# A change to a kernel

A Trainium2 kernel in raw Bass. Each change is traced through the code before it is run; then its result is given, and at the end why.

## The inputs

From the reference program:

~~~python
kernel_name = 'mk_xattn_seq_d2_seqx_r4_954af4'
~~~

The reference program's inputs, by name, type and shape:

~~~text
x: float32 [16, 256, 512]
ctx_2048: float32 [16, 256, 512]
mask_1x1xSxS2_fc1: float32 [1, 1, 256, 256]
mask_Bx1xSxS2_ff1: float32 [16, 1, 256, 256]
L0_xattn_ln1_s: float32 [512]
L0_xattn_ln1_b: float32 [512]
L0_xattn_w_qkv: float32 [512, 1536]
L0_xattn_b_qkv: float32 [1536]
L0_xattn_w_ao: float32 [512, 512]
L0_xattn_b_ao: float32 [512]
L0_xattn_ln2_s: float32 [512]
L0_xattn_ln2_b: float32 [512]
L0_xattn_w_q: float32 [512, 512]
L0_xattn_b_q: float32 [512]
L0_xattn_w_kv: float32 [512, 1024]
L0_xattn_b_kv: float32 [1024]
L0_xattn_w_co: float32 [512, 512]
L0_xattn_b_co: float32 [512]
L0_xattn_ln3_s: float32 [512]
L0_xattn_ln3_b: float32 [512]
L0_xattn_w1: float32 [512, 2048]
L0_xattn_b1: float32 [2048]
L0_xattn_w2: float32 [2048, 512]
L0_xattn_b2: float32 [512]
L1_xattn_ln1_w: float32 [512]
L1_xattn_ln1_b: float32 [512]
L1_xattn_ln2_w: float32 [512]
L1_xattn_ln2_b: float32 [512]
L1_xattn_maa_x: float32 [512]
L1_xattn_maa_w: float32 [512]
L1_xattn_maa_k: float32 [512]
L1_xattn_maa_v: float32 [512]
L1_xattn_maa_r: float32 [512]
L1_xattn_maa_g: float32 [512]
L1_xattn_maa_w1: float32 [512, 160]
L1_xattn_maa_w2: float32 [5, 32, 512]
L1_xattn_time_decay: float32 [512]
L1_xattn_decay_w1: float32 [512, 64]
L1_xattn_decay_w2: float32 [64, 512]
L1_xattn_faaaa: float32 [32, 16, 1]
L1_xattn_Wr: float32 [512, 512]
L1_xattn_Wk: float32 [512, 512]
L1_xattn_Wv: float32 [512, 512]
L1_xattn_Wg: float32 [512, 512]
L1_xattn_Wo: float32 [512, 512]
L1_xattn_gn_w: float32 [512]
L1_xattn_gn_b: float32 [512]
L1_xattn_fmaa_k: float32 [512]
L1_xattn_fmaa_r: float32 [512]
L1_xattn_fWk: float32 [512, 512]
L1_xattn_fWr: float32 [512, 512]
L1_xattn_fWv: float32 [512, 512]
~~~

## The kernel

This version passes the check below. Parts that the changes do not touch are left out, as marked.

~~~python
from contextlib import ExitStack
import concourse.bass as bass
import numpy as np
from concourse import mybir
F32 = mybir.dt.float32
F32R = mybir.dt.float32r
ALU = mybir.AluOpType
ACT = mybir.ActivationFunctionType
AX = mybir.AxisListType.X
P = 128
B, T, C = 16, 256, 512
KC = C // P
TC = T // P
NH, HD = 16, 32
HPC = P // HD
# ... lines 16 to 18 left out
DM, NMIX = 32, 5
# ... lines 20 to 33 left out
class Units:
    def __init__(self, uses):
        self.uses = uses
        self.at = {name: i for i, (name, _, _) in enumerate(uses)}
        self.per = {}
        self.order = {}
        for name, _, reader in uses:
            self.per[reader] = self.per.get(reader, 0) + 1
            self.order[name] = self.per[reader]
    def filled(self, it, name):
        return it * len(self.uses) + (self.at[name] + 1)
    def emptied(self, it, name):
        per = self.per[self.reader(name)]
        return it * per + (per + self.order[name])
    def emptied_last(self, it, name):
        return it * self.per[self.reader(name)] + self.order[name]
    def reader(self, name):
        return self.uses[self.at[name]][2]
    def unit(self, name):
        return self.uses[self.at[name]][1]
    def before(self, it, name):
        here = self.at[name]
        same = [u for u in self.uses if u[1] == self.unit(name)]
        k = same.index(self.uses[here])
        last = same[k - 1]
        per = self.per[last[2]]
        return last[2], it * per + (self.order[last[0]] + (per if k else 0))
def col(cols, name, c):
    return cols[:, COL_AT[name] + c:COL_AT[name] + c + 1]
def layernorm_stats(nc, x, stats, mv, ve):
    for tc in range(TC):
        nc.vector.bn_stats(stats[:, tc, :], x[:, tc, :])
    nc.vector.drain()
    for tc in range(TC):
        nc.vector.bn_aggr(mv[:, tc, :], stats[:, tc, :])
    nc.vector.drain()
    return nc.vector.tensor_scalar(ve[:, :], mv[:, :, 1], EPS, None, ALU.add)
def layernorm_apply(nc, x, mv, rstd, xhat):
    for tc in range(TC):
# ... lines 73 to 128 stand in the diff
        stats = sb("stats", P, TC, 6)
        mv = sb("mv", P, TC, 2)
        ve = sb("ve", P, TC)
        rstd = sb("rstd", P, TC)
        row_out = sb("row_out", P, C)
        ps = ctx.enter_context(nc.psum_tensor(tag + "ps", [P, 4, 512], F32))
        ps_s = ctx.enter_context(nc.psum_tensor(tag + "ps_s", [P, 2, TC, T], F32))
        ps_t = ctx.enter_context(nc.psum_tensor(tag + "ps_t", [P, 2, TC, T], F32))
        row_loaded, x_loaded, xb_loaded = sem("row_loaded"), sem("x_loaded"), sem("xb_loaded")
        enc_loaded, mask_loaded, out_stored = sem("enc_loaded"), sem("mask_loaded"), sem("out_stored")
        mask_released = sem("mask_released")
# ... lines 140 to 151 stand in the diff
        else:
            self_d = d["mask_self"].rearrange("a o (c p) n -> p (a o c) n", p=P)
        def head(k, h):
            return k * NH + (h + 1)
        def behind(k, n, lag):
# ... lines 157 to 162 stand in the diff
            with engine.Fori(1, B - 1) as k:
                body(k, ("attn", "lag", "front"))
            body(B - 1, ("attn", "lag"))
            body(B, ("lag",))
        with nc.Block() as block:
            @block.sync
            def _(sp):
                sp.sem_inc(out_stored, 16)
                if cross:
# ... lines 172 to 184 stand in the diff
                        sp.dma_start(enc[:, :, :], enc_d[k]).then_inc(enc_loaded, 16)
                def load_mask(k):
                    if cross:
                        sp.wait_ge(mask_released, k)
                        sp.dma_start(mask_in[:, :, :], mask_d[k]).then_inc(mask_loaded, 16)
                def load_xb(k):
                    if not first(k):
                        sp.wait_ge(emptied["dve"], units.emptied(k + 1, "out1"))
                    sp.dma_start(xb[:, :, :], x_d[k]).then_inc(xb_loaded, 16)
# ... lines 194 to 214 stand in the diff
                def body(k, parts):
                    for n in range(NH):
                        if n == 1 and "lag" in parts:
                            pool.wait_ge(xb_loaded, 16 * k)
                            nc.gpsimd.tensor_tensor(xb[:, :, :], xb[:, :, :],
                                                    row_out[:, :].unsqueeze(1).to_broadcast([P, TC, C]),
                                                    ALU.add).then_inc(xb_ready, 1)
                        kk, h = behind(k, n, 1)
                        if ("lag" if n < 1 else "attn") in parts:
                            pool.wait_ge(rsum_ready, head(kk, h))
# ... lines 225 to 231 stand in the diff
                iterations(pool, body)
# ... lines 233 to 263 stand in the diff
                            act.wait_ge(t_ready, head(k, n))
                            for tc in range(TC):
                                op = nc.scalar.activation(prob[:, n % 4, tc, :], t[:, n % 2, tc, :], ACT.Exp,
                                                          bias=tmin[:, n, tc:tc + 1], scale=-1.0,
                                                          accum_out=psums[:, n, tc:tc + 1])
                            op.then_inc(exp_done, 1)
                        kk, h = behind(k, n, LT)
                        if ("lag" if n < LT else "attn") in parts:
                            act.wait_ge(pt_filled, head(kk, h))
                            g = h // HPC
                            if not first(kk) or g >= 2:
# ... lines 275 to 290 stand in the diff
                    nc.vector.tensor_copy(mask[:, :, :], mask_in[:, :, :])
                    nc.vector.tensor_scalar(mneg[:, :, :], mask_in[:, :, :], -10000.0, 10000.0, ALU.mult, ALU.add)
                    nc.vector.drain()
# ... lines 294 to 299 stand in the diff
                    for n in range(NH):
                        if "attn" in parts:
                            dve.wait_ge(s_filled, head(k, n))
                            if not first(k) or n >= 2:
                                dve.wait_ge(exp_done, head(k, n - 2))
                            nc.vector.scalar_tensor_tensor(t[:, n % 2, :, :], ps_s[:, n % 2, :, :], -SCALE,
                                                           mask[:, :, :], ALU.mult, ALU.mult).then_inc(s_read, 1)
                            nc.vector.drain()
                            for tc in range(TC):
                                s = t[:, n % 2, tc, :]
                                op = nc.vector.tensor_tensor_reduce(
                                    out=s, in0=s, in1=mneg[:, tc, :], scale=1.0, scalar=3.0e38,
                                    op0=ALU.add, op1=ALU.min, accum_out=tmin[:, n, tc:tc + 1])
                            op.then_inc(t_ready, 1)
                        kk, h = behind(k, n, 1)
# ... lines 315 to 355 stand in the diff
                    what, i = name[:-1], int(name[-1])
                    if what in ("encT", "lnT"):
                        if what == "lnT":
# ... lines 359 to 365 stand in the diff
                                                         src[:, tc, (2 * i + a) * P:(2 * i + a + 1) * P],
# ... lines 367 to 392 stand in the diff
                            pe.wait_ge(emptied["dve"], units.emptied(k + 1, "v1"))
                        pe.wait_ge(pt_copied, head(kk, HPC * i + HPC - 1))
                        for kc in range(TC):
                            for g in range(HPC):
                                h = HPC * i + g
                                op = nc.tensor.matmul(u[HD * g:HD * (g + 1), 0:T], v[:, kc, h * HD:(h + 1) * HD],
                                                      probT[:, h % (2 * HPC), kc, :],
                                                      start=(kc == 0), stop=(kc == TC - 1))
                        op.then_inc(pv_done, 1)
                        pe.wait_ge(pv_done, kk * (NH // HPC) + (i + 1))
                        pe.sem_inc(filled, 1)
                        return
                    op.then_inc(filled, 1)
# ... lines 406 to 420 stand in the diff
                            pe.wait_ge(prob_ready, head(kk, h))
                            if not first(kk) or h >= 2:
                                pe.wait_ge(pt_copied, head(kk, h - 2))
                            for kc in range(TC):
                                for tc in range(TC):
                                    op = nc.tensor.transpose(ps_t[:, h % 2, kc, tc * P:(tc + 1) * P],
                                                             prob[:, h % 4, tc, kc * P:(kc + 1) * P], w["ident"][:, :])
                            op.then_inc(pt_filled, 1)
                        for name in FILLS.get(n, []):
                            reader, value = units.before(k + 1, name)
                            pe.wait_ge(emptied[reader], value)
                            if PART_OF[name] in parts:
                                fill(k, name)
                            else:
                                nc.tensor.drain()
                                pe.sem_inc(filled, 1)
                iterations(pe, body)
def phase_b(nc, d, w, dsem):
    with ExitStack() as ctx:
        def sb(name, *shape):
            return ctx.enter_context(nc.sbuf_tensor("b_" + name, list(shape), F32))
        def sem(name):
            return ctx.enter_context(nc.semaphore("b_" + name))
        units = Units([("lnT0", 0, "act"), ("lnT1", 1, "act")] +
                      [(f"up{i}", (i + 2) % 6, "act") for i in range(FC // 2)] +
                      [("down0", 6, "dve"), ("down1", 7, "dve")])
        NU = FC // 2
        x_in = sb("x_in", P, TC, C)
        xb = sb("xb", P, TC, C)
        x4 = sb("x4", P, TC, C)
        xhat = sb("xhat", P, TC, C)
        lnT = sb("lnT", P, KC, T)
# ... lines 453 to 456 left out
        mv = sb("mv", P, TC, 2)
        ve = sb("ve", P, TC)
        rstd = sb("rstd", P, TC)
        row_b2 = sb("row_b2", P, C)
        ps = ctx.enter_context(nc.psum_tensor("b_ps", [P, 8, 512], F32))
        row_loaded, x_loaded, x4_stored = sem("row_loaded"), sem("x_loaded"), sem("x4_stored")
        filled = sem("filled")
        emptied = {"act": sem("emptied_act"), "dve": sem("emptied_dve")}
        stats_ready, rstd_ready, xhat_ready = sem("stats_ready"), sem("rstd_ready"), sem("xhat_ready")
        xb_ready, x4_ready = sem("xb_ready"), sem("x4_ready")
        inner_ready, tanh_ready, gelu_ready = sem("inner_ready"), sem("tanh_ready"), sem("gelu_ready")
        x_d = d["x3"].rearrange("b (c p) n -> b p c n", p=P)
        x4_d = d["x4"].rearrange("b (c p) n -> b p c n", p=P)
        with nc.Block() as block:
            @block.sync
            def _(sp):
                sp.sem_inc(x4_stored, 16)
                sp.dma_start(x_in[:, :, :], x_d[0]).then_inc(x_loaded, 16)
                sp.dma_start(row_b2[:, :], d["rows"][ROWS.index("b2")].partition_broadcast(P)).then_inc(row_loaded, 16)
                sp.dma_start(w["w1"][:, :, :], d["w1"].rearrange("(c p) n -> p c n", p=P)).then_inc(dsem["w1"], 16)
                sp.dma_start(w["w2"][:, :, :], d["w2"].rearrange("(c p) n -> p c n", p=P)).then_inc(dsem["w2"], 16)
                for n in WEIGHTS_C:
                    rows = d[n].shape[0]
                    sp.dma_start(w[n][0:rows], d[n]).then_inc(dsem["c"], 16)
                with sp.Fori(0, B - 1) as it:
                    sp.wait_ge(xb_ready, it + 1)
                    sp.dma_start(x_in[:, :, :], x_d[it + 1]).then_inc(x_loaded, 16)
# ... lines 484 to 507 left out
            def _(act):
# ... lines 509 to 511 left out
                with act.Fori(0, B) as it:
                    for a in range(2):
                        name = f"lnT{a}"
                        act.wait_ge(filled, units.filled(it, name))
                        for c in range(2):
                            op = nc.scalar.activation(lnT[:, 2 * a + c, :], halves(name)[:, c, :], ACT.Identity,
                                                      bias=col(w["cols"], "ln3_b", 2 * a + c),
                                                      scale=col(w["cols"], "ln3_s", 2 * a + c))
                        op.then_inc(emptied["act"], 1)
                    for i in range(NU + 1):
                        if i < NU:
# ... lines 523 to 526 left out
                            for c in range(2):
                                bias = col(w["cols"], "b1", 2 * i + c)
# ... lines 529 to 536 left out
            def _(dve):
# ... lines 538 to 556 left out
                def item(it, last):
# ... lines 558 to 562 left out
                    for tc in range(TC):
                        name = f"down{tc}"
                        dve.wait_ge(filled, units.filled(it, name))
                        nc.vector.scalar_tensor_tensor(x4[:, tc, :], ps[:, units.unit(name), :], 0.5, xb[:, tc, :],
                                                       ALU.mult, ALU.add).then_inc(emptied["dve"], 1)
                    nc.vector.drain()
                    dve.sem_inc(x4_ready, 1)
# ... lines 570 to 574 left out
            def _(pe):
                def unit(it, name):
                    reader, value = units.before(it, name)
                    pe.wait_ge(emptied[reader], value)
                    return ps[:, units.unit(name), :]
                with pe.Fori(0, B) as it:
                    pe.wait_ge(xhat_ready, it + 1)
                    for a in range(2):
# ... lines 583 to 588 left out
                        op.then_inc(filled, 1)
                    pe.wait_ge(dsem["w1"], 16)
                    pe.wait_ge(emptied["act"], units.emptied(it, "lnT1"))
                    for i in range(NU):
                        u = unit(it, f"up{i}").rearrange("p (a n) -> p a n", a=2)
                        for a in range(2):
                            at = (2 * i + a) * P
                            for c in range(KC):
                                op = nc.tensor.matmul(u[:, a, :], w["w1"][:, c, at:at + P], lnT[:, c, :],
                                                      start=(c == 0), stop=(c == KC - 1))
                        op.then_inc(filled, 1)
                    pe.wait_ge(dsem["w2"], 16)
                    for tc in range(TC):
# ... lines 602 to 605 left out
                            op = nc.tensor.matmul(u, act2[:, m, tc * P:(tc + 1) * P], w["w2"][:, m, :],
                                                  start=(m == 0), stop=(m == FC - 1))
                        op.then_inc(filled, 1)
def phase_c(nc, d, out, w, dsem):
    STEPS = RS + 2
    MIX = ("w", "k", "r", "v", "g")
    FILLS = {0: [("g", "dve"), ("y", "dve")], 1: [("xaT", "act")], 2: [("t", "act")], 3: [("mw", "dve"), ("mk", "dve")],
# ... lines 613 to 615 left out
    PART_OF = {"g": "wkv", "y": "back", "zT": "back", "o": "back", "xcT": "back", "kk": "back", "rr": "back",
               "kv": "back"}
    order = [f for n in range(STEPS) for f in FILLS.get(n, [])]
    units = Units([(name, i % 2, reader) for i, (name, reader) in enumerate(order)])
    STEP_OF = {name: n for n in FILLS for name, _ in FILLS[n]}
    with ExitStack() as ctx:
        def sb(name, *shape, dtype=F32):
            return ctx.enter_context(nc.sbuf_tensor("c_" + name, list(shape), dtype))
        def sem(name):
            return ctx.enter_context(nc.semaphore("c_" + name))
        x_in = sb("x_in", P, TC, C)
        state1 = sb("state1", P, KC)
# ... lines 628 to 634 stand in the diff
        vh, vl = sb("vh", P, 2, KC, T, dtype=F32R), sb("vl", P, 2, KC, T, dtype=F32R)
        bonusT = sb("bonusT", P, 2, KC, T)
        g2T = sb("g2T", P, 2, KC, T)
        s0 = sb("s0", P, 2, KC, RS)
# ... lines 639 to 641 left out
        x5 = sb("x5", P, TC, C)
# ... lines 643 to 645 left out
        yc, xhat, xk2, kkT = bb, bb, bb, bb
# ... lines 647 to 657 left out
        ps = ctx.enter_context(nc.psum_tensor("c_ps", [P, 2, KC * T], F32))
        spread_loaded, spread_ready = sem("spread_loaded"), sem("spread_ready")
        late_loaded, zeros_ready = sem("late_loaded"), sem("zeros_ready")
        x_loaded, x5_loaded, s0_loaded, out_stored = sem("x_loaded"), sem("x5_loaded"), sem("s0_loaded"), sem("out_stored")
        filled = sem("filled")
        emptied = {"act": sem("emptied_act"), "dve": sem("emptied_dve")}
        stats_ready = {n: sem(n + "_stats_ready") for n in norm}
        rstd_ready = {n: sem(n + "_rstd_ready") for n in norm}
        xhat_ready = {n: sem(n + "_xhat_ready") for n in norm}
        shift_ready, xj_ready, ruk_ready, vh_ready = sem("shift_ready"), sem("xj_ready"), sem("ruk_ready"), sem("vh_ready")
        th_ready, g_used = sem("th_ready"), sem("g_used")
        vb_filled, a_ready, a0_ready, scanned = sem("vb_filled"), sem("a_ready"), sem("a0_ready"), sem("scanned")
        z_ready, summed, acc_read = sem("z_ready"), sem("summed"), sem("acc_read")
        yc_ready, sq_ready, gvar_ready, grstd_ready, zn_ready = (
            sem("yc_ready"), sem("sq_ready"), sem("gvar_ready"), sem("grstd_ready"), sem("zn_ready"))
        shift2_ready, kk_ready, out_ready = sem("shift2_ready"), sem("kk_ready"), sem("out_ready")
# ... lines 674 to 695 left out
        with nc.Block() as block:
# ... lines 697 to 737 left out
            def _(pool):
                nc.gpsimd.memset(tT[:, :, :], 0.0)
                nc.gpsimd.memset(wT[:, :, :, 0:1], 0.0).then_inc(zeros_ready, 1)
                def inverse_deviation(name, count):
                    _, _, ve, rstd = norm[name]
# ... lines 743 to 769 left out
            def _(act):
# ... lines 771 to 775 left out
                def shifted(name, dst, state, scale, bias):
                    nc.scalar.copy(dst[:, :, 0], state[:, :])
                    for c in range(KC):
                        op = nc.scalar.activation(dst[:, c, 1:T + 1], channels(name)[:, c, :], ACT.Identity,
                                                  bias=col(w["cols"], bias, c), scale=col(w["cols"], scale, c))
# ... lines 781 to 876 left out
                            op = nc.vector.scalar_tensor_tensor(x[:, c, :], dst[:, c, :], col(w["cols"], mix, c),
                                                                src[:, c, 1:T + 1], ALU.mult, ALU.add)
# ... lines 879 to 952 left out
                        nc.vector.scalar_tensor_tensor(by_token(gated), by_token(rrt), 1.0, tokens("kv"), ALU.add,
                                                       ALU.mult).then_inc(emptied["dve"], 1)
# ... lines 955 to 998 left out
            def _(pe):
# ... lines 1000 to 1022 left out
                def fill(k, name, other):
# ... lines 1024 to 1076 left out
                    elif name == "xcT":
                        pe.wait_ge(xhat_ready["ln2"], k)
# ... lines 1079 to 1088 left out
                    op.then_inc(filled, 1)
                def body(k, parts, par):
                    for n in range(STEPS):
                        if n < RS and "wkv" in parts:
                            if n == 0:
                                pe.wait_ge(spread_ready, 1)
                                pe.wait_ge(emptied["dve"], units.emptied_last(k + 1, "v"))
# ... lines 1096 to 1110 left out
                        for name, _ in FILLS.get(n, []):
                            reader, value = units.before(k + 1, name)
                            pe.wait_ge(emptied[reader], value)
                            if PART_OF.get(name, "front") in parts:
                                fill(k, name, 1 - par)
                            else:
# ... lines 1117 to 1133 stand in the diff
LATE_C = ("fWr", "fWv")
def build_program(nc, d, out):
# ... lines 1136 to 1152 stand in the diff
def kernel(**inputs):
    import concourse.bacc as bacc
    from concourse.bass_utils import run_bass_kernel_spmd
    g = {k: np.asarray(v) for k, v in inputs.items()}
    L0 = {k[9:]: v for k, v in g.items() if k.startswith("L0_xattn_")}
    L1 = {k[9:]: v for k, v in g.items() if k.startswith("L1_xattn_")}
    vectors = {
        "ln1_s": L0["ln1_s"], "ln1_b": L0["ln1_b"], "b_q": L0["b_qkv"][:C], "b_k": L0["b_qkv"][C:2 * C], "b_v": L0["b_qkv"][2 * C:],
# ... lines 1161 to 1203 left out
~~~

## The check

Each version is built for the chip and then run in the instruction-level simulator with its race detector on. The run must end, and the outputs must be finite and agree with the reference within bounds. A version can fail by a data race, a semaphore race, a deadlock, NaN or inf, wrong values, a read of memory that it has not written, or a refusal by the build. The simulator fills memory that was never written with NaN and refuses most reads of bytes that still belong to an earlier tile. The race detector takes semaphore waits and drains, with what follows from them, as order. Queue order serves between TensorE's matmuls and transposes, except in the row-tile case below; on another engine it does not order a compute instruction's write after an earlier compute instruction's read, whatever the distance. It also counts as data races, when nothing orders them, two engines on one PSUM bank and 32-partition quadrant, reads included; two matmuls from different row tiles of one tiling mode into one bank and quadrant; and two Pool instructions in which different Q7 cores both read or both write the same 16 partitions, the cores being counted from each operand's start partition. A wait on an engine's compute instruction covers its earlier compute instructions. Most reads of SBUF or PSUM bytes last written under another tensor's name are refused, padding included.

## Change 1, to the kernel above

~~~diff
--- before.py
+++ after.py
@@ -73,56 +73,48 @@
         last = nc.vector.tensor_scalar(xhat[:, tc, :], x[:, tc, :], mv[:, tc, 0:1], rstd[:, tc:tc + 1],
                                        ALU.subtract, ALU.mult)
     return last
-def load_attention_weights(sp, d, w, dsem, cross):
-    def load(name, key):
-        sp.dma_start(w[name][:, :, :], d["w_" + name].rearrange("(c p) n -> p c n", p=P)).then_inc(dsem[key], 16)
-    if cross:
-        load("q", "q_x_")
-        load("kv", "kv_x_")
-        load("co", "o_x_")
-    else:
-        sp.dma_start(w["ident"][:, :], d["ident"]).then_inc(dsem["ident"], 16)
-        sp.dma_start(w["cols"][:, :], d["cols"]).then_inc(dsem["cols"], 16)
-        load("qkv", "q_s_")
-        sp.sem_inc(dsem["kv_s_"], 16)
-        load("ao", "o_s_")
 def attention_phase(nc, d, w, dsem, cross):
     tag = "x_" if cross else "s_"
     ln_s, ln_b, b_q, b_k, b_v = ("ln2_s", "ln2_b", "b_qx", "b_kx", "b_vx") if cross else (
         "ln1_s", "ln1_b", "b_q", "b_k", "b_v")
     LT = 3
     FILLS = {0: ["k2", "ctx2"], 1: ["q3"], 2: ["k3"], 4: ["ctx3"], 5: ["v0"], 6: ["v1"], 7: ["out0"],
-             8: ["out1", "ctx0"], 9: ["encT0", "encT1"] if cross else [], 10: ["lnT0", "lnT1"], 11: ["q0"],
-             12: ["k0", "ctx1"], 13: ["q1"], 14: ["k1"], 15: ["q2"]}
+             8: ["out1", "ctx0"] + (["encT0", "encT1"] if cross else []), 9: ["lnT0", "lnT1"], 10: ["q0"],
+             11: ["k0"], 12: ["q1", "ctx1"], 13: ["k1"], 15: ["q2"]}
     PART = {"attn": ("k2", "q3", "k3", "v0", "v1", "ctx0", "ctx1"), "lag": ("ctx2", "ctx3", "out0", "out1"),
             "front": ("encT0", "encT1", "lnT0", "lnT1", "q0", "k0", "q1", "k1", "q2")}
     PART_OF = {name: part for part, names in PART.items() for name in names}
     SHIFT = {"attn": 0, "lag": -1, "front": 1}
-    BY_VECTOR = ("v0", "v1", "out0", "out1")
-    units = Units([(name, i % 4, "dve" if name in BY_VECTOR else "act")
+    units = Units([(name, i % 4, "act" if name in ("lnT0", "lnT1") else "dve")
                    for i, name in enumerate(name for n in range(NH) for name in FILLS.get(n, []))])
     with ExitStack() as ctx:
-        def sb(name, *shape):
-            return ctx.enter_context(nc.sbuf_tensor(tag + name, list(shape), F32))
+        def sb(name, *shape, dtype=F32):
+            return ctx.enter_context(nc.sbuf_tensor(tag + name, list(shape), dtype))
+        def split(name, *shape):
+            return sb(name + "_high", *shape, dtype=F32R), sb(name + "_low", *shape, dtype=F32R)
         def sem(name):
             return ctx.enter_context(nc.semaphore(tag + name))
         x_in = sb("x_in", P, TC, C)
         xb = sb("xb", P, TC, C)
         x_out = sb("x_out", P, TC, C)
-        xhat = sb("xhat", P, TC, C)
         lnT = sb("lnT", P, KC, T)
+        ln_parts = split("ln", P, KC, T)
         enc = sb("enc", P, TC, C) if cross else None
-        srcT = sb("encT", P, KC, T) if cross else lnT
-        qT = sb("qT", P, KC, T)
-        kz = sb("kz", P, NH, T)
+        src_parts = split("enc", P, KC, T) if cross else ln_parts
+        parts_qk = sb("parts_qk", P, 2, 4, 2, T, dtype=F32R)
+        HIGH, LOW = {"q": 1, "k": 2}, {"q": 0, "k": 3}
+        SLOTS = (slice(1, 3), slice(1, 4, 2), slice(0, 3, 2))
+        stack = sb("stack", 3 * HD, 2, HPC, KC, T, dtype=F32R)
         v = sb("v", P, TC, C)
-        ctxT = sb("ctxT", P, KC, T)
+        ctx_parts = split("ctx", P, KC, T)
+        weights = {n: split("w_" + n, P, KC, C) for n in ("q", "k", "v", "o")}
         mask_in = sb("mask_in", P, TC, T)
         mask = sb("mask", P, TC, T)
         mneg = sb("mneg", P, TC, T)
         t = sb("t", P, 2, TC, T)
         prob = sb("prob", P, 4, TC, T)
         probT = sb("probT", P, 2 * HPC, TC, T)
+        stage = probT[:, :, :, :].rearrange("p (s h) c n -> p s (h c n)", s=2)
         tmin = sb("tmin", P, NH, TC)
         psums = sb("psums", P, NH, TC)
         rsums = sb("rsums", P, NH, TC)
@@ -140,12 +132,18 @@
         filled = sem("filled")
         emptied = {"act": sem("emptied_act"), "dve": sem("emptied_dve")}
         stats_ready, rstd_ready, xhat_ready = sem("stats_ready"), sem("rstd_ready"), sem("xhat_ready")
-        xb_ready, out_ready, zeros_ready = sem("xb_ready"), sem("out_ready"), sem("zeros_ready")
+        xb_ready, out_ready = sem("xb_ready"), sem("out_ready")
+        weights_loaded = [sem("weights_loaded_0"), sem("weights_loaded_1")]
+        weight_high, weight_split = sem("weight_high"), sem("weight_split")
+        high_ready, ln_split, qk_split = sem("high_ready"), sem("ln_split"), sem("qk_split")
+        stacked = [sem(f"stacked_{g}") for g in range(HPC)]
         s_filled, s_read, t_ready = sem("s_filled"), sem("s_read"), sem("t_ready")
         exp_done, rsum_ready, prob_ready = sem("exp_done"), sem("rsum_ready"), sem("prob_ready")
         pt_filled, pt_copied, pv_done = sem("pt_filled"), sem("pt_copied"), sem("pv_done")
         x_d = d["x2" if cross else "x"].rearrange("b (c p) n -> b p c n", p=P)
         out_d = d["x3" if cross else "x2"].rearrange("b (c p) n -> b p c n", p=P)
+        qkv_d = [(d["w_kv"], 0), (d["w_kv"], 1)] if cross else [(d["w_qkv"], 1), (d["w_qkv"], 2)]
+        weights_d = [(d["w_q"] if cross else d["w_qkv"], 0)] + qkv_d + [(d["w_co" if cross else "w_ao"], 0)]
         if cross:
             enc_d = d["ctx_2048"].rearrange("b (c p) n -> b p c n", p=P)
             mask_d = d["mask_cross"].rearrange("b o (c p) n -> b p (o c) n", p=P)
@@ -157,6 +155,11 @@
             return (k, n - lag) if n >= lag else (k - 1, n - lag + NH)
         def first(k):
             return isinstance(k, int) and k == 0
+        SPLIT = [name for n in range(NH) for name in FILLS.get(n, []) if name[:-1] in ("q", "k", "ctx", "encT")]
+        QK = [name for name in SPLIT if name[0] in "qk"]
+        LATE = len([name for name in QK if PART_OF[name] == "attn"])
+        def high_done(k, name):
+            return (k + 1) * len(SPLIT) + (SPLIT.index(name) + 1)
         def iterations(engine, body):
             body(-1, ("front",))
             body(0, ("attn", "front"))
@@ -172,13 +175,33 @@
                     sp.dma_start(enc[:, :, :], enc_d[0]).then_inc(enc_loaded, 16)
                     sp.dma_start(mask_in[:, :, :], mask_d[0]).then_inc(mask_loaded, 16)
                 sp.dma_start(x_in[:, :, :], x_d[0]).then_inc(x_loaded, 16)
-                load_attention_weights(sp, d, w, dsem, cross)
                 if not cross:
+                    sp.dma_start(w["ident"][:, :], d["ident"]).then_inc(dsem["ident"], 16)
+                    sp.dma_start(w["cols"][:, :], d["cols"]).then_inc(dsem["cols"], 16)
                     sp.dma_start(mask_in[:, :, :], self_d).then_inc(mask_loaded, 16)
+                for i, (src, third) in enumerate(weights_d):
+                    if i >= 2:
+                        sp.wait_ge(weight_split, i - 1)
+                    sp.dma_start(stage[:, i % 2, :].rearrange("p (c n) -> p c n", c=KC),
+                                 src.rearrange("(c p) n -> p c n", p=P)[:, :, third * C:(third + 1) * C]
+                                 ).then_inc(weights_loaded[i % 2], 16)
                 sp.dma_start(row_out[:, :], d["rows"][ROWS.index("b_co" if cross else "b_ao")].partition_broadcast(P)
                              ).then_inc(row_loaded, 16)
+                def stack_up(split, pair):
+                    sp.wait_ge(qk_split, split)
+                    for g in range(HPC):
+                        for slot, pick in enumerate(SLOTS):
+                            sp.dma_start(
+                                stack[slot * HD:(slot + 1) * HD, :, g, 2 * pair:2 * pair + 2, :]
+                                .rearrange("p s i t -> p s (i t)").bitcast(F32),
+                                parts_qk[g * HD:(g + 1) * HD, pair, pick, :, :]
+                                .rearrange("p s i t -> p s (i t)").bitcast(F32)).then_inc(stacked[g], 16)
+                def first_pair(k):
+                    stack_up((k + 1) * 2 * KC + (QK.index("k1") + 1 - LATE - 2 * KC), 0)
+                def second_pair(k):
+                    stack_up((k + 1) * 2 * KC, 1)
                 def load_front(k):
-                    sp.wait_ge(xhat_ready, k)
+                    sp.wait_ge(filled, units.filled(k - 1, "lnT1"))
                     sp.dma_start(x_in[:, :, :], x_d[k]).then_inc(x_loaded, 16)
                     if cross:
                         sp.wait_ge(filled, units.filled(k - 1, "encT1"))
@@ -194,21 +217,26 @@
                 def store(k):
                     sp.wait_ge(out_ready, k + 1)
                     sp.dma_start(out_d[k], x_out[:, :, :]).then_inc(out_stored, 16)
+                first_pair(0)
                 load_front(1)
+                second_pair(0)
                 load_xb(0)
                 load_mask(1)
+                first_pair(1)
                 with sp.Fori(1, B - 1) as k:
                     load_front(k + 1)
+                    second_pair(k)
                     load_mask(k + 1)
                     load_xb(k)
                     store(k - 1)
+                    first_pair(k + 1)
+                second_pair(B - 1)
                 load_xb(B - 1)
                 store(B - 2)
                 store(B - 1)
                 sp.wait_ge(out_stored, (B + 1) * 16)
             @block.gpsimd
             def _(pool):
-                nc.gpsimd.memset(kz[:, :, :], 0.0).then_inc(zeros_ready, 1)
                 nc.gpsimd.memset(w["neghalf"][:, :], -0.5)
                 nc.gpsimd.drain()
                 pool.wait_ge(row_loaded, 16)
@@ -225,7 +253,7 @@
                             nc.gpsimd.tensor_tensor(prob[:, h % 4, :, :], prob[:, h % 4, :, :],
                                                     rsums[:, h, :].unsqueeze(2).to_broadcast([P, TC, T]),
                                                     ALU.mult).then_inc(prob_ready, 1)
-                        if n == 8 and "front" in parts:
+                        if n == 7 and "front" in parts:
                             pool.wait_ge(stats_ready, k + 2)
                             nc.gpsimd.tensor_tensor(rstd[:, :], ve[:, :], w["neghalf"][:, :],
                                                     ALU.pow).then_inc(rstd_ready, 1)
@@ -233,31 +261,37 @@
             @block.scalar
             def _(act):
                 act.wait_ge(dsem["cols"], 16)
-                act.wait_ge(zeros_ready, 1)
                 act.sem_inc(emptied["act"], units.per["act"])
+                for i, n in enumerate(weights):
+                    act.wait_ge(weights_loaded[i % 2], 16 * (i // 2 + 1))
+                    nc.scalar.copy(weights[n][0][:, :, :].rearrange("p c n -> p (c n)"),
+                                   stage[:, i % 2, :]).then_inc(weight_high, 1)
+                act.wait_ge(weight_split, 4)
                 def move(k, name):
-                    act.wait_ge(filled, units.filled(k + 1, name))
                     u = ps[:, units.unit(name), :]
                     two = u.rearrange("p (a n) -> p a n", a=2)
                     i = int(name[-1])
                     if name[:-1] == "encT":
-                        op = nc.scalar.copy(srcT[:, 2 * i:2 * i + 2, :], two)
+                        act.wait_ge(filled, units.filled(k + 1, name))
+                        nc.scalar.copy(src_parts[0][:, 2 * i:2 * i + 2, :], two).then_inc(high_ready, 1)
                     elif name[:-1] == "lnT":
+                        act.wait_ge(filled, units.filled(k + 1, name))
                         for a in range(2):
-                            op = nc.scalar.activation(lnT[:, 2 * i + a, :], two[:, a, :], ACT.Identity,
-                                                      bias=col(w["cols"], ln_b, 2 * i + a),
-                                                      scale=col(w["cols"], ln_s, 2 * i + a))
-                    elif name[0] == "q":
-                        op = nc.scalar.activation(qT[:, i, :], u[:, 0:T], ACT.Identity, bias=col(w["cols"], b_q, i))
-                    elif name[0] == "k":
-                        for g in range(HPC):
-                            rows = slice(HD * g, HD * (g + 1))
-                            op = nc.scalar.activation(kz[rows, HPC * i + g, :], u[rows, 0:T], ACT.Identity,
-                                                      bias=col(w["cols"], b_k, i)[rows, :])
+                            nc.scalar.activation(lnT[:, 2 * i + a, :], two[:, a, :], ACT.Identity,
+                                                 bias=col(w["cols"], ln_b, 2 * i + a),
+                                                 scale=col(w["cols"], ln_s, 2 * i + a))
+                        nc.scalar.drain()
+                        nc.scalar.copy(ln_parts[0][:, 2 * i:2 * i + 2, :],
+                                       lnT[:, 2 * i:2 * i + 2, :]).then_inc(emptied["act"], 1)
+                    elif name[0] in "qk":
+                        act.wait_ge(filled, units.filled(k + 1, name))
+                        nc.scalar.activation(parts_qk[:, i // 2, HIGH[name[0]], i % 2, :], u[:, 0:T], ACT.Identity,
+                                             bias=col(w["cols"], b_q if name[0] == "q" else b_k, i)
+                                             ).then_inc(high_ready, 1)
                     else:
-                        op = nc.scalar.activation(ctxT[:, i, :], u[:, 0:T], ACT.Identity,
-                                                  bias=col(w["cols"], b_v, i))
-                    op.then_inc(emptied["act"], 1)
+                        act.wait_ge(filled, units.filled(k + 1, name))
+                        nc.scalar.activation(ctx_parts[0][:, i, :], u[:, 0:T], ACT.Identity,
+                                             bias=col(w["cols"], b_v, i)).then_inc(high_ready, 1)
                 def body(k, parts):
                     for n in range(NH):
                         if "attn" in parts:
@@ -275,16 +309,22 @@
                                 act.wait_ge(pv_done, kk * (NH // HPC) + (g - 1))
                             nc.scalar.copy(probT[:, h % (2 * HPC), :, :], ps_t[:, h % 2, :, :]).then_inc(pt_copied, 1)
                         for name in FILLS.get(n, []):
-                            if units.reader(name) == "act":
-                                if PART_OF[name] in parts:
-                                    move(k, name)
-                                else:
-                                    nc.scalar.drain()
-                                    act.sem_inc(emptied["act"], 1)
+                            if name not in SPLIT and units.reader(name) == "dve":
+                                continue
+                            if PART_OF[name] in parts:
+                                move(k, name)
+                            else:
+                                nc.scalar.drain()
+                                act.sem_inc(high_ready if name in SPLIT else emptied["act"], 1)
                 iterations(act, body)
             @block.vector
             def _(dve):
                 dve.sem_inc(emptied["dve"], units.per["dve"])
+                for i, n in enumerate(weights):
+                    dve.wait_ge(weight_high, i + 1)
+                    nc.vector.tensor_tensor(weights[n][1][:, :, :].rearrange("p c n -> p (c n)"), stage[:, i % 2, :],
+                                            weights[n][0][:, :, :].rearrange("p c n -> p (c n)"),
+                                            ALU.subtract).then_inc(weight_split, 1)
                 def take_mask(k):
                     nc.vector.drain()
                     dve.wait_ge(mask_loaded, 16 * k + 16)
@@ -294,6 +334,47 @@
                     dve.sem_inc(mask_released, 1)
                 if not cross:
                     take_mask(0)
+                def move(k, name, parts):
+                    if PART_OF[name] not in parts:
+                        if units.reader(name) == "dve":
+                            nc.vector.drain()
+                            dve.sem_inc(emptied["dve"], 1)
+                        return
+                    i = int(name[-1])
+                    u = ps[:, units.unit(name), :]
+                    if name[:-1] == "lnT":
+                        dve.wait_ge(emptied["act"], units.emptied(k + 1, name))
+                        high, low = [x[:, 2 * i:2 * i + 2, :] for x in ln_parts]
+                        nc.vector.tensor_tensor(low, lnT[:, 2 * i:2 * i + 2, :], high, ALU.subtract).then_inc(ln_split, 1)
+                    elif name[:-1] == "encT":
+                        dve.wait_ge(high_ready, high_done(k, name))
+                        high, low = [x[:, 2 * i:2 * i + 2, :] for x in src_parts]
+                        nc.vector.tensor_tensor(low, u.rearrange("p (a n) -> p a n", a=2), high,
+                                                ALU.subtract).then_inc(emptied["dve"], 1)
+                    elif name[0] == "v":
+                        dve.wait_ge(filled, units.filled(k + 1, name))
+                        nc.vector.tensor_copy(v[:, i, :], u).then_inc(emptied["dve"], 1)
+                    elif name[:-1] == "out":
+                        if i == 0:
+                            dve.wait_ge(xb_ready, k)
+                            dve.wait_ge(out_stored, 16 * k)
+                        dve.wait_ge(filled, units.filled(k + 1, name))
+                        nc.vector.tensor_tensor(x_out[:, i, :], u, xb[:, i, :], ALU.add).then_inc(emptied["dve"], 1)
+                        if i == 1:
+                            nc.vector.drain()
+                            dve.sem_inc(out_ready, 1)
+                    else:
+                        dve.wait_ge(high_ready, high_done(k, name))
+                        if name[:-1] == "ctx":
+                            (high, low), bias = [x[:, i, :] for x in ctx_parts], b_v
+                        else:
+                            high, low = [parts_qk[:, i // 2, x[name[0]], i % 2, :] for x in (HIGH, LOW)]
+                            bias = b_q if name[0] == "q" else b_k
+                        nc.vector.scalar_tensor_tensor(low, u[:, 0:T], col(w["cols"], bias, i), high, ALU.add,
+                                                       ALU.subtract).then_inc(emptied["dve"], 1)
+                        if name in QK:
+                            nc.vector.drain()
+                            dve.sem_inc(qk_split, 1)
                 def body(k, parts):
                     if cross and "attn" in parts:
                         take_mask(k)
@@ -315,41 +396,27 @@
                         if ("lag" if n < 1 else "attn") in parts:
                             dve.wait_ge(exp_done, head(kk, h))
                             nc.vector.reciprocal(rsums[:, h, :], psums[:, h, :]).then_inc(rsum_ready, 1)
-                        if n == 7 and "front" in parts:
+                        if n == 6 and "front" in parts:
                             dve.wait_ge(x_loaded, 16 * k + 32)
                             layernorm_stats(nc, x_in, stats, mv, ve).then_inc(stats_ready, 1)
-                        if n == 9 and "front" in parts:
+                        if n == 8 and "front" in parts:
                             dve.wait_ge(rstd_ready, k + 2)
-                            layernorm_apply(nc, x_in, mv, rstd, xhat).then_inc(xhat_ready, 1)
+                            layernorm_apply(nc, x_in, mv, rstd, x_in).then_inc(xhat_ready, 1)
                         for name in FILLS.get(n - 1, []):
-                            if units.reader(name) != "dve":
-                                continue
-                            if PART_OF[name] not in parts:
-                                nc.vector.drain()
-                                dve.sem_inc(emptied["dve"], 1)
-                                continue
-                            i = int(name[-1])
-                            if name == "out0":
-                                dve.wait_ge(xb_ready, k)
-                                dve.wait_ge(out_stored, 16 * k)
-                            dve.wait_ge(filled, units.filled(k + 1, name))
-                            u = ps[:, units.unit(name), :]
-                            if name[0] == "v":
-                                op = nc.vector.tensor_copy(v[:, i, :], u)
-                            else:
-                                op = nc.vector.tensor_tensor(x_out[:, i, :], u, xb[:, i, :], ALU.add)
-                            op.then_inc(emptied["dve"], 1)
-                            if name == "out1":
-                                nc.vector.drain()
-                                dve.sem_inc(out_ready, 1)
+                            move(k, name, parts)
+                    for name in FILLS.get(NH - 1, []):
+                        move(k, name, parts)
                 iterations(dve, body)
             @block.tensor
             def _(pe):
-                wq, nq = (w["q"], 0) if cross else (w["qkv"], 0)
-                wk, nk = (w["kv"], 0) if cross else (w["qkv"], C)
-                wv, nv = (w["kv"], C) if cross else (w["qkv"], 2 * C)
-                wo = w["co" if cross else "ao"]
                 pe.wait_ge(dsem["ident"], 16)
+                def product(out, stationary, moving):
+                    (sh, sl), (mh, ml) = stationary, moving
+                    for c in range(KC):
+                        nc.tensor.matmul(out, sh[:, c, :], mh[:, c, :], start=(c == 0), stop=False)
+                        nc.tensor.matmul(out, sh[:, c, :], ml[:, c, :], start=False, stop=False)
+                        op = nc.tensor.matmul(out, sl[:, c, :], mh[:, c, :], start=False, stop=(c == KC - 1))
+                    return op
                 def fill(k, name):
                     u = ps[:, units.unit(name), :]
                     two = u.rearrange("p (a n) -> p a n", a=2)
@@ -359,7 +426,7 @@
                             pe.wait_ge(xhat_ready, k + 2)
                         else:
                             pe.wait_ge(enc_loaded, 16 * k + 32)
-                        src = xhat if what == "lnT" else enc
+                        src = x_in if what == "lnT" else enc
                         for a in range(2):
                             for tc in range(TC):
                                 op = nc.tensor.transpose(two[:, a, tc * P:(tc + 1) * P],
@@ -367,26 +434,20 @@
                                                          w["ident"][:, :])
                     elif what in ("q", "k"):
                         if name == "q0":
-                            pe.wait_ge(dsem["q_" + tag], 16)
-                            pe.wait_ge(emptied["act"], units.emptied(k + 1, "lnT1"))
-                        if name == "k0":
-                            pe.wait_ge(dsem["kv_" + tag], 16)
-                        weights, at, src = (wq, nq, lnT) if what == "q" else (wk, nk, srcT)
-                        at += i * P
-                        for c in range(KC):
-                            op = nc.tensor.matmul(u[:, 0:T], weights[:, c, at:at + P], src[:, c, :],
-                                                  start=(c == 0), stop=(c == KC - 1))
+                            pe.wait_ge(weight_split, 2)
+                            pe.wait_ge(ln_split, 2 * k + 4)
+                        if name == "k0" and cross:
+                            pe.wait_ge(emptied["dve"], units.emptied(k + 1, "encT1"))
+                        op = product(u[:, 0:T], [x[:, :, i * P:(i + 1) * P] for x in weights[what]],
+                                     ln_parts if what == "q" else src_parts)
                     elif what == "v":
-                        for c in range(KC):
-                            op = nc.tensor.matmul(u, srcT[:, c, i * P:(i + 1) * P], wv[:, c, nv:nv + C],
-                                                  start=(c == 0), stop=(c == KC - 1))
+                        pe.wait_ge(weight_split, 3)
+                        op = product(u, [x[:, :, i * P:(i + 1) * P] for x in src_parts], weights["v"])
                     elif what == "out":
                         if i == 0:
-                            pe.wait_ge(dsem["o_" + tag], 16)
-                            pe.wait_ge(emptied["act"], units.emptied(k + 1, "ctx3"))
-                        for c in range(KC):
-                            op = nc.tensor.matmul(u, ctxT[:, c, i * P:(i + 1) * P], wo[:, c, :],
-                                                  start=(c == 0), stop=(c == KC - 1))
+                            pe.wait_ge(weight_split, 4)
+                            pe.wait_ge(emptied["dve"], units.emptied(k + 1, "ctx3"))
+                        op = product(u, [x[:, :, i * P:(i + 1) * P] for x in ctx_parts], weights["o"])
                     else:
                         kk = k + SHIFT[PART_OF[name]]
                         if i == 0:
@@ -406,15 +467,14 @@
                 def body(k, parts):
                     for n in range(NH):
                         if "attn" in parts:
-                            m = n // HPC
-                            if n % HPC == 0:
-                                pe.wait_ge(emptied["act"], units.emptied(k + 1, f"k{m}") if m >= 2
-                                           else units.emptied_last(k + 1, f"k{m}"))
+                            m, g = n // HPC, n % HPC
+                            if m % 2 == 0:
+                                pe.wait_ge(stacked[g], 16 * 3 * (k * 2 + (m // 2 + 1)))
                             if not first(k) or n >= 2:
                                 pe.wait_ge(s_read, head(k, n - 2))
                             for tc in range(TC):
-                                op = nc.tensor.matmul(ps_s[:, n % 2, tc, :], qT[:, m, tc * P:(tc + 1) * P],
-                                                      kz[:, n, :], start=True, stop=True)
+                                op = nc.tensor.matmul(ps_s[:, n % 2, tc, :], stack[:, 0, g, m, tc * P:(tc + 1) * P],
+                                                      stack[:, 1, g, m, :], start=True, stop=True)
                             op.then_inc(s_filled, 1)
                         kk, h = behind(k, n, LT)
                         if ("lag" if n < LT else "attn") in parts:
@@ -628,7 +688,7 @@
         xaT = sb("xaT", P, KC, T + 1)
         sx = sb("sx", P, KC, T)
         xmix = sb("xmix", P, 2, KC, T)
-        tT = w["tT"]
+        tT = sb("tT", P, NMIX, T)
         decT = sb("decT", DD, T)
         wT = sb("wT", P, 2, KC, T)
         kT, rT = sb("kT", P, 2, KC, T), sb("rT", P, 2, KC, T)
@@ -1117,17 +1177,6 @@
                                 nc.tensor.drain()
                                 pe.sem_inc(filled, 1)
                 iterations(pe, body)
-def carve(arena, names):
-    out, at = {}, 0
-    for name, shape in names:
-        n = int(np.prod(shape))
-        v = arena[:, at:at + n]
-        if len(shape) == 2:
-            v = v.rearrange("p (a n) -> p a n", n=shape[1])
-        out[name] = v
-        at += n
-    return out
-WEIGHTS_A = [("qkv", (KC, 3 * C)), ("kv", (KC, 2 * C)), ("ao", (KC, C)), ("q", (KC, C)), ("co", (KC, C))]
 WEIGHTS_C = {"Wk": (KC, C), "Wv": (KC, C), "Wr": (KC, C), "Wg": (KC, C), "maa_w1": (KC, NMIX * DM),
              "maa_w2": (2, C), "decay_w1": (KC, DD), "decay_w2": (C,), "same_head": (P,), "gather": (P + RS - 1,),
              "Wo": (KC, C), "fWk": (KC, C)}
@@ -1136,17 +1185,15 @@
     with ExitStack() as ctx:
         def sb(name, *shape):
             return ctx.enter_context(nc.sbuf_tensor("w_" + name, list(shape), F32))
-        arena = sb("arena", P, 8 * C * C // P)
         w = {"ident": sb("ident", P, P), "cols": sb("cols", P, NCOL), "neghalf": sb("neghalf", P, TC)}
         dsem = {n: ctx.enter_context(nc.semaphore("loaded_" + n))
-                for n in ("ident", "cols", "q_s_", "kv_s_", "o_s_", "q_x_", "kv_x_", "o_x_", "w1", "w2", "c")}
+                for n in ("ident", "cols", "w1", "w2", "c")}
         d["x2"] = nc.dram_tensor("x2", (B, T, C), F32, kind="Internal").ap()
         d["x3"] = nc.dram_tensor("x3", (B, T, C), F32, kind="Internal").ap()
         d["x4"] = nc.dram_tensor("x4", (B, T, C), F32, kind="Internal").ap()
-        weights_c = carve(arena, list(WEIGHTS_C.items()) + [("tT", (NMIX, T))])
-        weights = {**w, **carve(arena, WEIGHTS_A)}
-        attention_phase(nc, d, weights, dsem, cross=False)
-        attention_phase(nc, d, weights, dsem, cross=True)
+        attention_phase(nc, d, w, dsem, cross=False)
+        attention_phase(nc, d, w, dsem, cross=True)
+        weights_c = {n: sb(n, P, *shape) for n, shape in WEIGHTS_C.items()}
         with nc.sbuf_tensor("w_w1", [P, KC, FF], F32) as w1, nc.sbuf_tensor("w_w2", [P, FC, C], F32) as w2:
             phase_b(nc, d, {**w, **weights_c, "w1": w1, "w2": w2}, dsem)
         phase_c(nc, d, out, {**w, **weights_c}, dsem)
~~~

### Trace

1. The hunks, in order.
- `load_attention_weights` goes. `FILLS` moves encT to 8, lnT to 9, q0 to 10, k0 to 11, q1 and ctx1 to 12, k1 to 13. Only lnT has reader `act`.
- New buffers: `ln_parts`, `src_parts`, `parts_qk`, `stack`, `ctx_parts`, `weights`, and `stage`, a view of `probT`. `xhat`, `qT`, `kz`, `ctxT` go.
- New semaphores: `weights_loaded`, `weight_high`, `weight_split`, `high_ready`, `ln_split`, `qk_split`, `stacked`.
- sync: staged weights, `stack_up`, and `load_front` on `filled`. Pool: no `kz` memset, `rstd` at n=7. Scalar: high parts. Vector: low parts, stats at 6, apply in place at 8. Tensor: three-term products, scores from `stack`.
- `tT` becomes a phase C tensor; the arena becomes single tensors.

2. Space, cross phase, bytes per partition. x_in, xb, x_out, lnT, enc, v: 6×4096 = 24576. ln, enc and ctx pairs: 24576. parts_qk 2·4·2·256·4 = 16384. stack 2·4·4·256·4 = 32768. Weights 8×8192 = 65536. Masks 6144, t 4096, prob 8192, probT 16384, row_out 2048, small ones about 470. Total about 201200, plus ident 512 and the columns. The limit is about 208 KiB, so about 10 KiB remain. PSUM is still 4+2+2 banks. In phases B and C the separate weights replace a 65536-byte arena from which the same shapes and tT were carved, so growth is padding only.

3. Weight staging. `stage` is [P, 2, 2048], and KC·C = 2048. For i=2 sync waits `weight_split` 1; vector increments that after `wait_ge(weight_high, 1)`, so both readers of slot 0 are done. Loads 0 and 2 share `weights_loaded[0]`, waited at 16 and 32; load 2 starts only after 16 was consumed. Does scalar overwrite the stage through `probT`? `act.wait_ge(weight_split, 4)` precedes its bodies. The stage is the same tensor name, so the other-name rule is not met. Scalar's first wait is on `cols`, which sync loads before any weight in the self phase and which remains set in cross. No cycle.

4. Ring counts. Self has 18 uses (16 dve, 2 act); cross has 20 (18 and 2). Each body goes through every name on PE and on its reader, including skipped ones. SPLIT names get one `high_ready` each per body in FILLS order, so `(k + 1) * len(SPLIT) + index + 1` names the right one. For q, k, ctx and encT, scalar reads PSUM after `filled`, vector after `high_ready`, and PE refills after vector's `emptied`. The two engines are never in the bank together.

5. Could a fill wait on something later? Cross n=8: encT1 is use 11, unit 3, last used by out0 at n=7; vector empties it in step 8, which needs score 8, issued before PE's fills. lnT0 at n=9 needs out1, emptied at vector step 9, after score 9. q0 at 10 needs `ln_split` from vector step 10, after score 10. Self: ctx2 at n=0 takes unit 1 from q2 at n=15; vector's added loop `for name in FILLS.get(NH - 1, [])` empties it before the next body. k3 in cross likewise follows q2. No cycle.

6. `qk_split`. QK order is k2, q3, k3, q0, k0, q1, k1, q2; LATE = 3. Body -1 gives 5, body 0 gives 3 more (8), then 5 (13). `first_pair(0)` waits 8+(7-3-8) = 4: q0, k0, q1, k1 done. `second_pair(0)` waits 8. `first_pair(1)` waits 12, met in body 0. Last: `second_pair(15)` waits 128 = 16·8, met in body 15. Each increment follows a vector drain, and vector had waited on scalar's high write.

7. Does sync's order deadlock? In trip k, `load_front(k+1)` needs lnT1 of body k-1, `second_pair(k)` needs vector step 3 of body k, the loads and store need at most step 9, and `first_pair(k+1)` needs step 14. Scores at n=8 need the second pair, issued after step 3. Score 0 of body k+1 needs the first pair, whose inputs do not depend on that score. The order is monotone.

8. `stacked[g]` gets 3·16 per pair. PE waits 48(2k+1) at n=0..3 and 48(2k+2) at n=8..11: 48 and 96 at k=0, 1488 and 1536 at k=15. The Trainium skill's DMA page warns that two DMAs in flight on one semaphore can meet a wait early. Here all three of a group are awaited in full. Can the second pair's increments meet the first wait? The second is issued after vector step 3, which waited score 3, hence all four first-pair waits were passed. The next first pair follows score 14. Closed.

9. Reuse of `stack` and `parts_qk`. First pair of k+1 is written after score 14, and pair 0 is read by scores 0–7. Second pair of k+1 is written after body k+1's step 3, past score 15 of k. Scalar's q0 in body k overwrites pair 0 of `parts_qk`; it waits `filled` of q0, and PE had passed the stacked waits at n=0..3, so those DMAs had landed. q2 at n=15 likewise follows the waits at n=8..11.

10. Values. SLOTS select (1,2), (1,3), (0,2): q high·k high, q high·k low, q low·k high. They go to partitions 0, 32, 64 of `stack`, with all 96 written before a read. Sources are [32,2,512] after the rearrange, as are destinations. Low is (u + bias) - high, so the missing term is only low·low. In `product`, the first matmul starts, the last stops, in one bank. `weights_d` order q, k, v, o matches the dictionary.

11. Operand legality. DMA page: an fp32r destination casts unless both sides are read as F32, and `.bitcast(F32)` on both ends avoids a cast on sync. The score operands therefore reach PE as copies of rounded fp32r values. Whether the builder objects to an fp32r matmul operand filled by a DMA, the Trainium skill does not say; nothing printed shows a refusal. DVE takes one PSUM input per instruction.

12. In-place `x_in`. Stats are drained before the apply, PE waits `xhat_ready` k+2, and the reload waits `filled` of lnT1, which covers the transposes. The residual uses `xb`, not `x_in`. `rstd` follows `stats_ready`, and vector's step 8 follows `rstd_ready`.

13. Overwrites of split operands. Self `ln_parts` for k+1 are written after lnT filled at n=9; PE's last readers, v0 and v1, are at 5 and 6. Cross enc parts are written after n=8, also later than v1. `lnT` reuse: q0's wait on `ln_split` precedes the next lnT fill, and scalar's own copy is separated by its drains. ctx0 at n=8 follows out1 in PE order. `k0` in cross waits encT1 emptied; self `k0` follows q0's `ln_split`.

14. Phases B and C: weights are loaded and read under one name each. `tT` is memset under its own name before use. Phase C's partial-row reads are left out and decide nothing here.

15. The riskiest new access is the DMA from `parts_qk` into `stack` beside the scores; it closes on `pe.wait_ge(stacked[g], 16 * 3 * (k * 2 + (m // 2 + 1)))` together with the `qk_split` counts. No fault was found, so the forecast is a pass, with some doubt left over the fp32r operands.

Verdict before the run: it passes the check (chance of passing: 77 in 100).

### Result

The version passed the check.

## Why change 1 passed

A near version deadlocked:

~~~text
DeadlockException: Deadlock detected!
simulate(): machine quiescent with 19 timeline(s) still parked — deadlock:
  core 0 I-1248: parked on SemWait { wait: SyncWait { sync_type: semaphore, id: 124, ant_name: Some("s_high_ready"), wait_mode: sem_ge_imm, wait_value: Some(10), wait_reg: None }, receive_overhead_ns: 7 }
  core 0 I-2062: parked on SemWait { wait: SyncWait { sync_type: semaphore, id: 127, ant_name: Some("s_q_stacked"), wait_mode: sem_ge_imm, wait_value: Some(192), wait_reg: None }, receive_overhead_ns: 12 }
[cut]
~~~

From that version to this one (the hunks that bear on the fault; 7 others are left out):

~~~diff
--- before.py
+++ after.py
@@ -157,4 +158,5 @@
         SPLIT = [name for n in range(NH) for name in FILLS.get(n, []) if name[:-1] in ("q", "k", "ctx", "encT")]
         QK = [name for name in SPLIT if name[0] in "qk"]
+        LATE = len([name for name in QK if PART_OF[name] == "attn"])
         def high_done(k, name):
             return (k + 1) * len(SPLIT) + (SPLIT.index(name) + 1)
@@ -186,15 +188,19 @@
                 sp.dma_start(row_out[:, :], d["rows"][ROWS.index("b_co" if cross else "b_ao")].partition_broadcast(P)
                              ).then_inc(row_loaded, 16)
-                def stack_up(k, *names):
-                    for name in names:
-                        what, i = name[0], int(name[1])
-                        sp.wait_ge(qk_split, (k + 1) * 2 * KC + (QK.index(name) + 1))
-                        high, low = qk_parts[what]
-                        for slot, part in enumerate((high, high, low) if what == "q" else (high, low, high)):
-                            for g in range(HPC):
-                                sp.dma_start(stack[what][slot * HD:(slot + 1) * HD, HPC * i + g, :].bitcast(F32),
-                                             part[g * HD:(g + 1) * HD, :].bitcast(F32)).then_inc(stacked[what], 16)
+                def stack_up(split, pair):
+                    sp.wait_ge(qk_split, split)
+                    for g in range(HPC):
+                        for slot, pick in enumerate(SLOTS):
+                            sp.dma_start(
+                                stack[slot * HD:(slot + 1) * HD, :, g, 2 * pair:2 * pair + 2, :]
+                                .rearrange("p s i t -> p s (i t)").bitcast(F32),
+                                parts_qk[g * HD:(g + 1) * HD, pair, pick, :, :]
+                                .rearrange("p s i t -> p s (i t)").bitcast(F32)).then_inc(stacked[g], 16)
+                def first_pair(k):
+                    stack_up((k + 1) * 2 * KC + (QK.index("k1") + 1 - LATE - 2 * KC), 0)
+                def second_pair(k):
+                    stack_up((k + 1) * 2 * KC, 1)
                 def load_front(k):
-                    sp.wait_ge(xhat_ready, k)
+                    sp.wait_ge(filled, units.filled(k - 1, "lnT1"))
                     sp.dma_start(x_in[:, :, :], x_d[k]).then_inc(x_loaded, 16)
                     if cross:
@@ -212,18 +218,18 @@
                     sp.wait_ge(out_ready, k + 1)
                     sp.dma_start(out_d[k], x_out[:, :, :]).then_inc(out_stored, 16)
-                stack_up(-1, *QK[3:])
-                stack_up(0, *QK[:3])
+                first_pair(0)
                 load_front(1)
+                second_pair(0)
                 load_xb(0)
                 load_mask(1)
-                stack_up(0, *QK[3:])
+                first_pair(1)
                 with sp.Fori(1, B - 1) as k:
-                    stack_up(k, *QK[:3])
                     load_front(k + 1)
+                    second_pair(k)
                     load_mask(k + 1)
                     load_xb(k)
                     store(k - 1)
-                    stack_up(k, *QK[3:])
-                stack_up(B - 1, *QK[:3])
+                    first_pair(k + 1)
+                second_pair(B - 1)
                 load_xb(B - 1)
                 store(B - 2)
@@ -280,8 +286,5 @@
                     elif name[0] in "qk":
                         act.wait_ge(filled, units.filled(k + 1, name))
-                        seq = k + SHIFT[PART_OF[name]]
-                        if not (isinstance(k, int) and k < 0) or i >= 1:
-                            act.wait_ge(stacked[name[0]], 16 * 3 * HPC * (seq * KC + i))
-                        nc.scalar.activation(qk_parts[name[0]][0][:, :], u[:, 0:T], ACT.Identity,
+                        nc.scalar.activation(parts_qk[:, i // 2, HIGH[name[0]], i % 2, :], u[:, 0:T], ACT.Identity,
                                              bias=col(w["cols"], b_q if name[0] == "q" else b_k, i)
                                              ).then_inc(high_ready, 1)
@@ -464,13 +468,12 @@
                     for n in range(NH):
                         if "attn" in parts:
-                            m = n // HPC
-                            if n % HPC == 0:
-                                pe.wait_ge(stacked["q"], 16 * 3 * HPC * (k * KC + m + 1))
-                                pe.wait_ge(stacked["k"], 16 * 3 * HPC * (k * KC + m + 1))
+                            m, g = n // HPC, n % HPC
+                            if m % 2 == 0:
+                                pe.wait_ge(stacked[g], 16 * 3 * (k * 2 + (m // 2 + 1)))
                             if not first(k) or n >= 2:
                                 pe.wait_ge(s_read, head(k, n - 2))
                             for tc in range(TC):
-                                op = nc.tensor.matmul(ps_s[:, n % 2, tc, :], stack["q"][:, n, tc * P:(tc + 1) * P],
-                                                      stack["k"][:, n, :], start=True, stop=True)
+                                op = nc.tensor.matmul(ps_s[:, n % 2, tc, :], stack[:, 0, g, m, tc * P:(tc + 1) * P],
+                                                      stack[:, 1, g, m, :], start=True, stop=True)
                             op.then_inc(s_filled, 1)
                         kk, h = behind(k, n, LT)
~~~

The easiest place to break is sync's wait on `qk_split`. Vector's `move` returns early for a name whose part is absent and raises only `emptied["dve"]`, so body -1 counts five splits (q0, k0, q1, k1, q2) out of eight QK names.

`first_pair` subtracts `LATE`, which is 3: `first_pair(0)` waits 8+(7-3-8) = 4, met at k1 of body -1. `second_pair(0)` waits 8, met at k3 of body 0.

The near version waited `(k + 1) * 2 * KC + (QK.index(name) + 1)`. For q0 in `stack_up(-1, *QK[3:])` that is 4, but only q0 and k0 can be split before q1, so the count stops at 2. Sync issues no stacking DMA. Scalar's q1 waits `stacked["q"]` for 16·3·4·1 = 192, and vector waits `high_ready` 10, which is q1's place if ctx1 still comes before q1 there, as in the kernel before change 1; that version's `FILLS` is not printed. Both numbers are in the message. The message does not name the engine of the wait at 192: scalar's q1 and tensor's first score both wait that value.

This version also drops scalar's stacked wait, since `parts_qk` holds both pairs. The deciding rule comes from the code: a wait must count only increments that are executed.

On a chip. No chip run of this version is shown, and a pass in the simulator leaves that open.

The trace in hindsight. The forecast was right, and step 6 decided it: 5 increments in body -1, 8 after k3 of body 0, 13 after its front. The recount agrees: waits of 4, 8 and 12 are met, and 128 is 5 + 15·8 + 3. Step 8's 48, 96, 1488 and 1536 also hold, as do step 2's total of about 201200 bytes and step 5's units. Step 1 is wrong in one detail: it lists ctx1 among the moved names, but ctx1 was already at 12, and q1 moved in front of it. 

Step 9 closes what scalar's removed stacked wait used to protect: the PE waits before the q0 and q2 fills prove the DMAs landed.

The result settles step 11's doubt: the build accepts fp32r score operands filled by a bitcast DMA. Step 14 rested partly on left-out phase C lines.

To carry over. When a semaphore is raised only for work that runs, and prologue iterations skip some names, recount the first waits from the executed increments. Then follow who is blocked behind each wait.
